# A change to a kernel

A Trainium2 kernel in raw Bass. Each change is traced through the code before it is run; then its result is given, and at the end why.

## The inputs

The reference program's inputs, by name, type and shape:

~~~text
x: float32 [8, 256, 256]
ctx_1024: float32 [8, 256, 256]
mask_BxS2_bk0: bool [8, 256]
g_xattn: float32 [2]
g_ffn: float32 [2]
L0_xattn_Wq: float32 [256, 256]
L0_xattn_bq: float32 [256]
L0_xattn_Wk: float32 [256, 256]
L0_xattn_bk: float32 [256]
L0_xattn_Wv: float32 [256, 256]
L0_xattn_bv: float32 [256]
L0_xattn_Wp: float32 [256, 256]
L0_xattn_bp: float32 [256]
L0_ffn_router_w: float32 [8, 256]
L0_ffn_router_b: float32 [8]
L0_ffn_W: float32 [8, 256, 512]
L0_ffn_V: float32 [8, 256, 512]
L0_ffn_W_out: float32 [8, 512, 256]
L1_xattn_W_Q: float32 [256, 256]
L1_xattn_b_Q: float32 [256]
L1_xattn_W_K: float32 [256, 256]
L1_xattn_b_K: float32 [256]
L1_xattn_W_V: float32 [256, 256]
L1_xattn_b_V: float32 [256]
L1_xattn_W_O: float32 [256, 256]
L1_xattn_b_O: float32 [256]
L1_ffn_gate_w: float32 [16, 256]
L1_ffn_Wg: float32 [16, 1024, 256]
L1_ffn_Wu: float32 [16, 1024, 256]
L1_ffn_Wd: float32 [16, 256, 1024]
L1_ffn_Sg: float32 [512, 256]
L1_ffn_Su: float32 [512, 256]
L1_ffn_Sd: float32 [256, 512]
~~~

## The kernel

This version passes the check below. Parts that the changes do not touch are left out, as marked.

~~~python
from contextlib import ExitStack
import concourse.bass as bass
import concourse.mybir as mybir
ACT = mybir.ActivationFunctionType
ALU = mybir.AluOpType
AX = mybir.AxisListType
F32 = mybir.dt.float32
F32R = mybir.dt.float32r
BF16 = mybir.dt.bfloat16
U8 = mybir.dt.uint8
I32 = mybir.dt.int32
U32 = mybir.dt.uint32
P = 128
D = 256
KT = D // P
B = 8
S = 256
ST = S // P
N = B * S
NT = N // P
# ... lines 21 to 25 left out
SLOTS = 4096
# ... lines 27 to 33 left out
    def __init__(self, eng, sem):
        self.eng, self.sem, self.base, self.n = eng, sem, 0, 0
    def at(self, base):
        self.base, self.n = base, 0
# ... lines 38 to 43 left out
    def __init__(self, take):
        super().__init__()
        self.take = take
# ... lines 47 to 54 left out
def bcast(row, n):
    return row.to_broadcast([n, row.shape[-1]])
# ... lines 57 to 92 left out
def attention(nc, c, layer, x_src, weights, biases, mask, router, logits, experts, x_dst, xn_dst):
    causal = layer == 0
    with ExitStack() as ctx:
        def sb(name, shape, dt=F32):
            return ctx.enter_context(nc.sbuf_tensor(f"{name}_{layer}", shape, dt))
# ... lines 98 to 102 left out
        bias = sb("bias", [P, 4, D])
# ... lines 104 to 149 left out
        with nc.Block() as block:
# ... lines 151 to 284 left out
            def _(act):
# ... lines 286 to 323 left out
                def exps(b, quads):
                    for g in quads:
                        wait(act, s["pv_done"], 4 * b + g - 1)
                        for j in range(4):
# ... lines 328 to 330 left out
                            act.activation(probs[i % 8][:, 0:w], pt[i % 2][:, 0:w], ACT.Exp,
                                           scale=float(HD) ** -0.5).then_inc(s["exp_done"], 1)
# ... lines 333 to 365 left out
            def _(dve):
# ... lines 367 to 374 left out
                if not causal:
# ... lines 376 to 380 left out
                    dve.tensor_scalar(mask_neg[:], mask_neg[:], NEG, None, ALU.mult).then_inc(s["mask_ready"], 1)
                    dve.wait_ge(s["mask_ready"], 1)
                def moments_of(chain, x, st, mo, to, ready):
# ... lines 384 to 390 left out
                    dve.tensor_scalar(to[:], mo[:, :, 1], EPS, None, ALU.add).then_inc(ready, 1)
# ... lines 392 to 402 left out
                def projections(b, par):
# ... lines 404 to 407 left out
                    for rank, n in enumerate(ORDER):
# ... lines 409 to 425 left out
                        dve.tensor_tensor(to, bank, row, ALU.add).then_inc(s["qkv_ready"], 1)
# ... lines 427 to 432 left out
                def maxes(b, g):
                    for k in range(4):
                        for half in range(2):
# ... lines 436 to 439 left out
                            dve.tensor_reduce(to, ps[i % 2][:, 0:w].rearrange("p (a k) -> p a k", a=blocks),
                                              AX.X, ALU.max).then_inc(s["maxes"], 1)
# ... lines 442 to 475 left out
                def residual(b):
# ... lines 477 to 483 left out
                    dve.scalar_tensor_tensor(x_new[:], proj[:], c.tgate[:, layer:layer + 1], xr[:],
                                             ALU.mult, ALU.add).then_inc(s["out_ready"], 1)
# ... lines 486 to 538 left out
            def _(pe):
# ... lines 540 to 624 left out
                def scores_t(b, par, g):
                    q, k = q_st[par], k_st[par]
                    for j in range(4):
                        half, h8, i = j % 2, 2 * g + j // 2, 4 * g + j
                        rows = slice(64 * half, 64 * half + 50)
                        at = h8 * S
# ... lines 631 to 730 left out
                a2(0, None, False, (0, 1))
                run(pe, step)
                c0(B - 1, B - 1)
# ... lines 734 to 747 stand in the diff
            return nc.alloc_semaphore(name=f"{name}_r{layer}")
        iota_hi_i, iota_hi = sb("iota_hi_i", [P, HI], I32), sb("iota_hi", [P, HI])
        ids_i, ids = sb("ids_i", [P, NT], I32), sb("ids", [P, NT])
        spare_p, spare_i, spare = sb("spare_p", [P, 16], I32), sb("spare_i", [P, 16], I32), sb("spare", [P, 16])
        before, ones = sb("before", [P, P]), sb("ones", [P, P])
        diag = sb("diag", [P, GE])
        rank_e = sb("rank_e", [P, E])
        not_first = sb("not_first", [P, E, NT])
        rb = sb("rb", [P, E])
        lg, tmp, tmp2 = sb("lg", [P, NT, E]), sb("tmp", [P, NT, E]), sb("tmp2", [P, NT, E])
        best, best2, pick = sb("best", [P, NT]), sb("best2", [P, NT]), sb("pick", [P, NT])
        ratio, p1, p2 = sb("ratio", [P, NT]), sb("p1", [P, NT]), sb("p2", [P, NT])
        one1, one2 = sb("one1", [P, NT, E]), sb("one2", [P, NT, E])
        sel, wt = sb("sel", [P, NT, E]), sb("wt", [P, NT, E])
        totals, through = sb("totals", [P, E, NT]), sb("through", [P, E, NT])
        pos, pos_i = sb("pos", [P, NT, E]), sb("pos_i", [P, NT, E], I32)
        hi_i, lo_i = sb("hi_i", [P, NT, E], I32), sb("lo_i", [P, NT, E], I32)
        hi_f, lo_f = sb("hi_f", [P, NT, E]), sb("lo_f", [P, NT, E])
        one_hi = [sb(f"one_hi{i}", [P, CT, E, HI]) for i in range(2)]
        one_lo = [sb(f"one_lo{i}", [P, CT, E, 3, 16]) for i in range(2)]
        spread, lists = sb("spread", [P, GE, 48]), sb("lists", [P, 2, 48])
        idx_f, idx_i = sb("idx_f", [P, 2, 16]), sb("idx_i", [P, 2, 16], I32)
        if not top2:
            thr, cand = sb("thr", [P, E], I32), sb("cand", [P, E], I32)
            part, add = sb("part", [P, E]), sb("add", [P, E], I32)
            need = sb("need", [P, E])
        tables, loaded = sem("tables"), sem("loaded")
        step_done, exp_ready = sem("step_done"), sem("exp_ready")
        counted, count_in = sem("counted"), sem("count_in")
# ... lines 777 to 976 stand in the diff
            return ctx.enter_context(nc.sbuf_tensor(f"{name}_{kind}", shape, dt))
        def sem(name):
            return nc.alloc_semaphore(name=f"{name}_{kind}")
        wn = 1 if shared else 2
# ... lines 981 to 991 left out
        ys = [sb(f"ys{i}", [P, T, D]) for i in range(2)]
        if shared:
            res = [sb(f"res{i}", [P, T, D]) for i in range(2)]
        else:
            from_rows = [sb(f"from_rows{i}", [P, T], I32) for i in range(2)]
# ... lines 997 to 1002 stand in the diff
        def pair_of(par, m, left):
            return c.banks[2 * (use_ab(par, m, left) % 2):][:2]
        def turn_pair(par):
            return (par * U + M) % 2
        def a_w(w, k, m):
            return w[:, k * 512 + m * P:k * 512 + (m + 1) * P]
        def b_w(w, k, m):
# ... lines 1010 to 1018 left out
        with nc.Block() as block:
            @block.sync
            def _(sp):
# ... lines 1022 to 1025 left out
                if shared:
                    for e in range(E):
# ... lines 1028 to 1030 left out
                        sp.dma_start(xg[par][:], c.row_group(x_rows, e, T)).then_inc(s[f"rows_in{par}"], 16)
                        if e >= 2:
                            sp.wait_ge(s["y_read"], y_credit + T * (e - 1))
                            sp.dma_start(c.row_group(dst, e - 2, T), ys[par][:]).then_inc(s[f"stored{par}"], 16)
                        sp.dma_start(res[par][:], c.row_group(base, e, T)).then_inc(s[f"res_in{par}"], 16)
                    for e in range(E - 2, E):
                        sp.wait_ge(s["y_read"], y_credit + T * (e + 1))
# ... lines 1038 to 1043 stand in the diff
                    def refill(n, buf):
                        sp.wait_ge(s["w_lo"], 4 * (n + 1))
                        c.settle(sp)
                        sp.wait_ge(s["w_loaded"], 16 * (n + 2))
                        c.settle(sp)
                        load_w(n + 2, buf)
                    with sp.Fori(0, E // 2 - 1) as i:
                        for j in range(2 * CH):
                            refill(2 * CH * i + j, j % 2)
                    for n in range((E - 2) * CH, E * CH - 2):
                        refill(n, n % 2)
                    sp.wait_ge(s["w_loaded"], 16 * E * CH)
# ... lines 1056 to 1061 stand in the diff
                    pool.wait_ge(s["from_copied"], e + 1)
                    c.settle(pool)
                    for t in range(T):
                        pool.indirect_dma_start(
                            out=xg[par][:, t, :], out_offset=None, in_=x_rows,
# ... lines 1067 to 1072 left out
                def expert(e, par, k, left):
                    pool.tensor_copy(wt[par][:], c.wt[:, bass.ds(e * T, T)]).then_inc(s["wt_copied"], 1)
                    pool.tensor_copy(to_rows[par][:], c.idx[:, bass.ds(e * T, T)]).then_inc(s["to_copied"], 1)
# ... lines 1076 to 1079 left out
                    pool.wait_ge(s["y_read"], y_credit + T * (e + 1))
                    c.settle(pool)
                    for t in range(T):
                        pool.indirect_dma_start(
# ... lines 1084 to 1086 left out
                            compute_op=ALU.add).then_inc(s["added"], 16)
                    pool.wait_ge(s["added"], 16 * T * (e + 1))
# ... lines 1089 to 1091 left out
            def _(act):
                def hi_piece(n, buf, j):
                    at = slice(j * PIECE, (j + 1) * PIECE)
# ... lines 1095 to 1097 left out
                    act.copy(w_hi[buf][:, at], w_raw[buf % wn][:, at]).then_inc(s["w_hi"], 1)
                def x_part(n, par, pair):
                    act.wait_ge(s["x_turned"], n + 2)
                    if T == 4:
                        for k in range(KT):
                            last = act.copy(x_hi[par][:, k], c.banks[2 * pair + k][:])
# ... lines 1104 to 1109 stand in the diff
                hi_piece(0, 0, 3)
                def expert(e, par, k, left):
                    for m in range(M):
                        g = e * M + m
                        if m == M - 1 and left:
# ... lines 1115 to 1128 left out
            def _(dve):
                def lo_piece(n, buf, j):
                    at = slice(j * PIECE, (j + 1) * PIECE)
                    dve.wait_ge(s["w_hi"], 4 * n + j + 1)
                    dve.tensor_tensor(w_lo[buf][:, at], w_raw[buf % wn][:, at], w_hi[buf][:, at].bitcast(F32),
                                      ALU.subtract).then_inc(s["w_lo"], 1)
                def x_part(n, par, pair):
# ... lines 1136 to 1140 left out
                    else:
                        flat = "p k t -> p (k t)"
                        last = dve.tensor_tensor(x_lo[par][:].rearrange(flat), c.banks[2 * pair][:],
                                                 x_hi[par][:].bitcast(F32).rearrange(flat), ALU.subtract)
                    last.then_inc(s["pair_read"], 1)
                dve.sem_inc(s["y_read"], y_credit)
                dve.sem_inc(s["pair_read"], 1)
                for j in range(3):
                    lo_piece(0, 0, j)
                x_part(0, 0, 0)
# ... lines 1151 to 1156 stand in the diff
                    piece = None if shared else piece_of(e, par, m, left)
                    if piece and (m % 4 or CH == 2):
                        lo_piece(*piece)
                    dve.wait_ge(s["h_hi"], g + 1)
                    dve.tensor_tensor(h_lo[m % 2][:], h[m % 2][:], h_hi[m % 2][:].bitcast(F32), ALU.subtract
# ... lines 1162 to 1167 stand in the diff
                        if m == M - 1 and left:
                            x_part(e + 1, 1 - par, turn_pair(par))
                        hidden(e, par, m, left)
                    if left:
                        hidden(e + 1, 1 - par, 0, left - 1)
                    dve.wait_ge(s["y_done"], (e + 1) * M + 2)
# ... lines 1174 to 1179 left out
                    for t in range(T):
                        bank = c.banks[4 + (par % YB) * T + t][:, 0:D]
                        if shared:
                            dve.scalar_tensor_tensor(ys[par][:, t, :], bank, c.tgate[:, 3:4], res[par][:, t, :],
                                                     ALU.mult, ALU.add).then_inc(s["y_read"], 1)
                        else:
# ... lines 1186 to 1191 stand in the diff
                pe.sem_inc(s["x_turned"], 1)
                def turn_rows(par, pair):
                    for k in range(KT):
                        for t in range(T):
# ... lines 1196 to 1201 left out
                rows_count = 16 if shared else 16 * T
                def ab(e, par, m, left):
                    buf = chunk_par(par, m // 4)
                    if m % 4 == 0:
# ... lines 1206 to 1211 stand in the diff
                                                (x_hi[par][:, k], x_lo[par][:, k]), first=k == 0, last=k == KT - 1)
                    last.then_inc(s["ab_filled"], 1)
                def y(e, par, m):
                    buf = chunk_par(par, m // 4)
                    pe.wait_ge(s["h_lo"], e * M + m + 1)
                    if m % 4 == 0:
                        pe.wait_ge(s["w_lo"], 4 if shared else 4 * (e * CH + m // 4) + 4)
                    if m == 0:
                        pe.wait_ge(s["y_read"], T * (e + 1))
                    for t in range(T):
                        at = slice(t * P, (t + 1) * P)
                        last = split_matmul(pe, c.banks[4 + (par % YB) * T + t][:, 0:D],
                                            (h_hi[m % 2][:, at], h_lo[m % 2][:, at]),
# ... lines 1225 to 1230 stand in the diff
                ab(0, 0, 0, 1)
                ab(0, 0, 1, 1)
                def expert(e, par, k, left):
                    for m in range(2, M):
                        if m == M - 1 and left:
                            pe.wait_ge(s[f"rows_in{1 - par}"], rows_count * (k + 1 + par))
                            pe.wait_ge(s["pair_read"], e * U + M)
                            turn_rows(1 - par, turn_pair(par))
                        ab(e, par, m, left)
                        y(e, par, m - 2)
                    for m in range(2):
                        if left:
# ... lines 1243 to 1248 stand in the diff
    def ctx_rows(self, b):
        return self.ctx_t[bass.ds(b, 1)].rearrange("o p k t -> p (o k) t")
    def tokens(self, x):
# ... lines 1252 to 1268 left out
def build(nc, ins, out):
    c = Shared()
    with ExitStack() as ctx:
        c.sems = ctx
        def sb(name, shape, dt=F32):
            return ctx.enter_context(nc.sbuf_tensor(name, shape, dt))
        def sem(name):
            return ctx.enter_context(nc.semaphore(name))
        def dram(name, shape, dt=F32):
            return nc.dram_tensor(name, shape, dt, kind="Internal").ap()
        c.banks = [ctx.enter_context(nc.psum_tensor(f"bank{i}", [P, 512], F32)) for i in range(8)]
# ... lines 1280 to 1282 left out
        c.gates, c.tgate = sb("gates", [P, 4]), sb("tgate", [P, 4])
        c.logits = sb("logits", [P, NT, 16])
# ... lines 1285 to 1289 left out
        c.router_b = ins["L0_ffn_router_b"]
        c.qkv_dram = [dram(f"{n}_dram", [S, D]) for n in ("q", "k", "v")]
        c.ao_dram = dram("ao_dram", [S, D])
        c.idx_dram, c.wt_dram = dram("idx_dram", [SLOTS], I32), dram("wt_dram", [SLOTS])
        c.idx, c.wt = sb("idx", [P, SLOT_TILES], I32), sb("wt", [P, SLOT_TILES])
        c.zeros_set, c.spare_zeroed = sem("zeros_set"), sem("spare_zeroed")
        x0, xn0 = dram("x0", [N + SPARE, D]), dram("xn0", [N + SPARE, D])
        x1, xn1 = dram("x1", [N, D]), dram("xn1", [N, D])
        c.with_spare = [x0, xn0]
        with nc.sbuf_tensor("zeros", [P, SPARE // P * D], F32) as c.zeros:
# ... lines 1300 to 1304 left out
        route(nc, c, 0, c.logits[:, :, 0:8], 8)
        experts(nc, c, "top2", 8, 4, 1, ins["L0_ffn"], xn0, x0)
        nc.clear_and_free_semaphores(nc.allocated_since(layer_0))
        nc.all_engine_barrier()
# ... lines 1309 to 1316 stand in the diff
    import concourse.bacc as bacc
    from concourse.bass_utils import run_bass_kernel_spmd
    def by_row_tile(w):
# ... lines 1320 to 1348 left out
    ins = {name: nc.dram_tensor(name, value.shape, mybir.dt.from_np(value.dtype), kind="ExternalInput").ap()
# ... lines 1350 to 1354 left out
~~~

## The check

Each version is built for the chip and then run in the instruction-level simulator with its race detector on. The run must end, and the outputs must be finite and agree with the reference within bounds. A version can fail by a data race, a semaphore race, a deadlock, NaN or inf, wrong values, a read of memory that it has not written, or a refusal by the build. The simulator fills memory that was never written with NaN and refuses most reads of bytes that still belong to an earlier tile.

## Change 1, to the kernel above

~~~diff
--- before.py
+++ after.py
@@ -734,14 +734,15 @@
                 c1a(B - 1, None)
                 c1b(B - 1)
                 c2(B - 1, None)
-def route(nc, c, layer, logits, experts):
-    top2 = layer == 0
-    E, cap = experts, SLOTS // experts
-    HI = cap // 16
-    GE = P // HI
-    CT = 4
+class Routing:
     BITS = 30
-    with ExitStack() as ctx:
+    def __init__(self, nc, c, ctx, layer, logits, experts, sums):
+        top2 = layer == 0
+        E, cap = experts, SLOTS // experts
+        HI = cap // 16
+        GE = P // HI
+        CT = 4
+        BITS = Routing.BITS
         def sb(name, shape, dt=F32):
             return ctx.enter_context(nc.sbuf_tensor(f"{name}_r{layer}", shape, dt))
         def sem(name):
@@ -777,200 +778,219 @@
         rows_ready, rows_used = sem("rows_ready"), sem("rows_used")
         lists_out, lists_in = sem("lists_out"), sem("lists_in")
         lists_ready = sem("lists_ready")
-        sums, lists_bank = c.banks[0], c.banks[1:3]
+        lists_bank = c.banks[1:3]
         counts = {"n": 0}
+        dve, pe = nc.vector, nc.tensor
+        def link(instruction):
+            counts["n"] += 1
+            instruction.then_inc(step_done, 1)
+            dve.wait_ge(step_done, counts["n"])
+        def over_e(x):
+            return x.unsqueeze(2).to_broadcast([P, NT, E])
+        def over_t(x):
+            return x.unsqueeze(1).to_broadcast([P, NT, E])
+        gate = c.tgate[:, 2 + layer:3 + layer]
+        def vector_start():
+            dve.wait_ge(tables, 11 + E)
+            dve.tensor_copy(iota_hi[:], iota_hi_i[:])
+            dve.tensor_copy(ids[:], ids_i[:])
+            link(dve.tensor_scalar(spare_i[:], spare_p[:], cap - 1, None, ALU.bitwise_and))
+            link(dve.tensor_scalar(spare[:], spare_i[:], float(N), None, ALU.add))
+            if not top2:
+                link(dve.tensor_reduce(best[:], logits, AX.X, ALU.max))
+                dve.tensor_tensor(lg[:], logits, over_e(best[:]), ALU.subtract).then_inc(exp_ready, 1)
+                dve.wait_ge(exp_ready, 2)
+                link(dve.tensor_reduce(best2[:], lg[:], AX.X, ALU.add))
+                link(dve.reciprocal(best2[:], best2[:]))
+                link(dve.tensor_tensor(lg[:], lg[:], over_e(best2[:]), ALU.mult))
+                link(dve.memset(thr[:], 0))
+        def open_bit(n):
+            last = n == BITS
+            if not last:
+                link(dve.tensor_scalar(cand[:], thr[:], 1 << (BITS - 1 - n), None, ALU.bitwise_or))
+            link(dve.tensor_tensor(tmp[:], lg[:], over_t((thr if last else cand)[:].bitcast(F32)),
+                                   ALU.is_gt if last else ALU.is_ge))
+            dve.tensor_reduce(part[:], tmp[:].rearrange("p t e -> p e t"), AX.X, ALU.add).then_inc(count_in, 1)
+        def count_bit(n):
+            pe.wait_ge(count_in, n + 1)
+            pe.matmul(sums[:, 0:E], ones[:], part[:], start=True, stop=True).then_inc(counted, 1)
+        def close_bit(n):
+            dve.wait_ge(counted, n + 1)
+            link(dve.tensor_scalar(add[:], sums[:, 0:E], float(cap), float(1 << (BITS - 1 - n)),
+                                   ALU.is_ge, ALU.mult))
+            link(dve.tensor_tensor(thr[:], thr[:], add[:], ALU.bitwise_or))
+        def vector_end():
+            if top2:
+                dve.wait_ge(loaded, 16)
+                link(dve.tensor_tensor(lg[:], logits, over_t(rb[:]), ALU.add))
+                def first_best(x, top, one):
+                    link(dve.tensor_reduce(top[:], x[:], AX.X, ALU.max))
+                    link(dve.tensor_tensor(tmp[:], x[:], over_e(top[:]), ALU.is_equal))
+                    link(dve.tensor_tensor(tmp[:], tmp[:], over_t(rank_e[:]), ALU.mult))
+                    link(dve.tensor_reduce(pick[:], tmp[:], AX.X, ALU.max))
+                    link(dve.tensor_tensor(one[:], tmp[:], over_e(pick[:]), ALU.is_equal))
+                first_best(lg, best, one1)
+                link(dve.scalar_tensor_tensor(tmp2[:], one1[:], -3e38, lg[:], ALU.mult, ALU.add))
+                first_best(tmp2, best2, one2)
+                dve.tensor_tensor(ratio[:], best2[:], best[:], ALU.subtract).then_inc(exp_ready, 1)
+                dve.wait_ge(exp_ready, 2)
+                link(dve.tensor_scalar(p1[:], ratio[:], 1.0, None, ALU.add))
+                link(dve.reciprocal(p1[:], p1[:]))
+                link(dve.tensor_tensor(p2[:], ratio[:], p1[:], ALU.mult))
+                link(dve.tensor_tensor(wt[:], one1[:], over_e(p1[:]), ALU.mult))
+                link(dve.tensor_tensor(tmp[:], one2[:], over_e(p2[:]), ALU.mult))
+                link(dve.tensor_tensor(wt[:], wt[:], tmp[:], ALU.add))
+                link(dve.tensor_scalar(wt[:], wt[:], gate, None, ALU.mult))
+                dve.tensor_tensor(sel[:], one1[:], one2[:], ALU.add).then_inc(count_in, 1)
+            else:
+                dve.wait_ge(counted, BITS + 1)
+                link(dve.tensor_scalar(need[:], sums[:, 0:E], -1.0, float(cap), ALU.mult, ALU.add))
+                link(dve.tensor_copy(sel[:], tmp[:]))
+                dve.tensor_tensor(tmp[:], lg[:], over_t(thr[:].bitcast(F32)), ALU.is_equal
+                                  ).then_inc(count_in, 1)
+                dve.wait_ge(count_in, BITS + 2)
+                link(dve.tensor_scalar(wt[:], lg[:], gate, None, ALU.mult))
+            def ranks(n):
+                dve.wait_ge(counted, n)
+                link(dve.tensor_copy(totals[:], c.banks[4][:, 0:NT * E].rearrange("p (t e) -> p e t", e=E)))
+                link(dve.tensor_tensor_scan(through[:].rearrange("p e t -> p (e t)"),
+                                            not_first[:].rearrange("p e t -> p (e t)"),
+                                            totals[:].rearrange("p e t -> p (e t)"), 0.0, ALU.mult, ALU.add))
+                link(dve.tensor_tensor(through[:], through[:], totals[:], ALU.subtract))
+                link(dve.tensor_tensor(pos[:], c.banks[3][:, 0:NT * E].rearrange("p (t e) -> p t e", e=E),
+                                       through[:].rearrange("p e t -> p t e"), ALU.add))
+            if top2:
+                ranks(1)
+                link(dve.tensor_scalar(tmp[:], pos[:], float(cap), None, ALU.is_lt))
+                link(dve.tensor_tensor(sel[:], sel[:], tmp[:], ALU.mult))
+            else:
+                ranks(BITS + 2)
+                link(dve.tensor_tensor(pos[:], pos[:], over_t(need[:]), ALU.is_lt))
+                link(dve.tensor_tensor(tmp[:], tmp[:], pos[:], ALU.mult))
+                dve.tensor_tensor(sel[:], sel[:], tmp[:], ALU.add).then_inc(count_in, 1)
+                ranks(BITS + 3)
+            link(dve.tensor_scalar(tmp[:], sel[:], -4096.0, 4096.0, ALU.mult, ALU.add))
+            link(dve.tensor_tensor(pos_i[:], pos[:], tmp[:], ALU.add))
+            link(dve.tensor_scalar(hi_i[:], pos_i[:], 4, None, ALU.logical_shift_right))
+            link(dve.tensor_scalar(lo_i[:], pos_i[:], 15, None, ALU.bitwise_and))
+            link(dve.tensor_copy(hi_f[:], hi_i[:]))
+            link(dve.tensor_copy(lo_f[:], lo_i[:]))
+            for q in range(NT // CT):
+                at = slice(q * CT, (q + 1) * CT)
+                if q >= 2:
+                    dve.wait_ge(rows_used, q - 1)
+                flat = "p t e -> p (t e)"
+                n = CT * E
+                rows = one_lo[q % 2][:].rearrange("p t e v l -> p (t e) v l")
+                dve.tensor_tensor(one_hi[q % 2][:].rearrange("p t e h -> p (t e) h"),
+                                  hi_f[:, at].rearrange(flat).unsqueeze(2).to_broadcast([P, n, HI]),
+                                  iota_hi[:].unsqueeze(1).to_broadcast([P, n, HI]), ALU.is_equal)
+                link(dve.tensor_tensor(rows[:, :, 2],
+                                       lo_f[:, at].rearrange(flat).unsqueeze(2).to_broadcast([P, n, 16]),
+                                       iota_hi[:, 0:16].unsqueeze(1).to_broadcast([P, n, 16]), ALU.is_equal))
+                dve.tensor_tensor(one_lo[q % 2][:, :, :, 0, :], one_lo[q % 2][:, :, :, 2, :],
+                                  ids[:, at].unsqueeze(2).unsqueeze(3).to_broadcast([P, CT, E, 16]), ALU.mult)
+                dve.tensor_tensor(rows[:, :, 1], rows[:, :, 2],
+                                  wt[:, at].rearrange(flat).unsqueeze(2).to_broadcast([P, n, 16]), ALU.mult
+                                  ).then_inc(rows_ready, 1)
+            dve.wait_ge(rows_used, NT // CT)
+            for g in range(2):
+                link(dve.tensor_tensor(spread[:], lists_bank[g][:, 0:GE * 48].rearrange(
+                    "p (e v) -> p e v", e=GE), diag[:].unsqueeze(2).to_broadcast([P, GE, 48]), ALU.mult))
+                link(dve.tensor_reduce(lists[:, g], spread[:].rearrange("p e v -> p v e"), AX.X, ALU.add))
+            link(dve.tensor_scalar(idx_f[:], lists[:, :, 32:48], -1.0, 1.0, ALU.mult, ALU.add))
+            link(dve.tensor_tensor(idx_f[:], idx_f[:], spare[:].unsqueeze(1).to_broadcast([P, 2, 16]), ALU.mult))
+            link(dve.tensor_tensor(idx_f[:], idx_f[:], lists[:, :, 0:16], ALU.add))
+            dve.tensor_copy(idx_i[:], idx_f[:]).then_inc(lists_ready, 1)
+            dve.wait_ge(lists_ready, 1)
+        def tensor_end():
+            flat = "p a b -> p (a b)"
+            for n in range(1 if top2 else 2):
+                pe.wait_ge(count_in, n + 1 + (0 if top2 else BITS + 1))
+                x = (sel if n or top2 else tmp)[:].rearrange(flat)
+                pe.matmul(c.banks[3][:, 0:NT * E], before[:], x, start=True, stop=True)
+                pe.matmul(c.banks[4][:, 0:NT * E], ones[:], x, start=True, stop=True).then_inc(counted, 1)
+            for q in range(NT // CT):
+                pe.wait_ge(rows_ready, q + 1)
+                for g in range(2):
+                    for t in range(CT):
+                        last = pe.matmul(lists_bank[g][:, 0:GE * 48],
+                                         one_hi[q % 2][:, t, g * GE:(g + 1) * GE].rearrange(flat),
+                                         one_lo[q % 2][:, t, g * GE:(g + 1) * GE].rearrange(
+                                             "p e v l -> p (e v l)"),
+                                         start=q == 0 and t == 0, stop=q == NT // CT - 1 and t == CT - 1)
+                last.then_inc(rows_used, 1)
+        def tables_by(pool):
+            pool.iota(iota_hi_i[:], [[1, HI]], base=0, channel_multiplier=0).then_inc(tables, 1)
+            pool.iota(ids_i[:], [[P, NT]], base=0, channel_multiplier=1).then_inc(tables, 1)
+            pool.iota(spare_p[:], [[1, 16]], base=0, channel_multiplier=16).then_inc(tables, 1)
+            pool.memset(before[:], 1.0).then_inc(tables, 1)
+            pool.memset(ones[:], 1.0).then_inc(tables, 1)
+            pool.memset(diag[:], 1.0).then_inc(tables, 1)
+            for e in range(E):
+                pool.memset(rank_e[:, e:e + 1], float(E - e)).then_inc(tables, 1)
+            pool.memset(not_first[:], 1.0).then_inc(tables, 1)
+            pool.wait_ge(tables, 7 + E)
+            pool.memset(not_first[:, :, 0:1], 0.0).then_inc(tables, 1)
+            pool.affine_select(out=before[:], in_=before[:], compare_op=ALU.is_gt, fill=0.0, base=0,
+                               pattern=[[1, P]], channel_multiplier=-1).then_inc(tables, 1)
+            pool.affine_select(out=diag[:], in_=diag[:], compare_op=ALU.is_ge, fill=0.0, base=0,
+                               pattern=[[-HI, GE]], channel_multiplier=1).then_inc(tables, 1)
+            pool.wait_ge(tables, 10 + E)
+            pool.affine_select(out=diag[:], in_=diag[:], compare_op=ALU.is_ge, fill=0.0, base=HI - 1,
+                               pattern=[[HI, GE]], channel_multiplier=-1).then_inc(tables, 1)
+            pool.wait_ge(tables, 11 + E)
+        def lists_by(sp):
+            sp.wait_ge(lists_ready, 1)
+            sp.dma_start(c.idx_dram.rearrange("(g p l) -> p g l", g=2, l=16), idx_i[:]).then_inc(lists_out, 16)
+            sp.dma_start(c.wt_dram.rearrange("(g p l) -> p g l", g=2, l=16), lists[:, :, 16:32]
+                         ).then_inc(lists_out, 16)
+            sp.wait_ge(lists_out, 32)
+            with nc.allow_non_contiguous_dma(reason="4096 words of lists, once"):
+                sp.dma_start(c.idx[:], c.idx_dram.rearrange("(t p) -> p t", p=P)).then_inc(lists_in, 16)
+                sp.dma_start(c.wt[:], c.wt_dram.rearrange("(t p) -> p t", p=P)).then_inc(lists_in, 16)
+            sp.wait_ge(lists_in, 32)
+        def exp_by(act):
+            act.wait_ge(exp_ready, 1)
+            if top2:
+                act.activation(ratio[:], ratio[:], ACT.Exp).then_inc(exp_ready, 1)
+            else:
+                act.activation(lg[:], lg[:], ACT.Exp).then_inc(exp_ready, 1)
+        self.vector_start, self.vector_end, self.tensor_end = vector_start, vector_end, tensor_end
+        self.open_bit, self.count_bit, self.close_bit = open_bit, count_bit, close_bit
+        self.tables_by, self.lists_by, self.exp_by = tables_by, lists_by, exp_by
+        self.tables, self.tables_total = tables, 11 + E
+        self.bias, self.loaded = rb, loaded
+def route(nc, c, layer, logits, experts):
+    with ExitStack() as ctx:
+        routing = Routing(nc, c, ctx, layer, logits, experts, c.banks[0])
         with nc.Block() as block:
             @block.sync
             def _(sp):
-                if top2:
-                    sp.dma_start(rb[:], bcast(c.router_b, P)).then_inc(loaded, 16)
-                sp.wait_ge(lists_ready, 1)
-                sp.dma_start(c.idx_dram.rearrange("(g p l) -> p g l", g=2, l=16), idx_i[:]).then_inc(lists_out, 16)
-                sp.dma_start(c.wt_dram.rearrange("(g p l) -> p g l", g=2, l=16), lists[:, :, 16:32]
-                             ).then_inc(lists_out, 16)
-                sp.wait_ge(lists_out, 32)
-                with nc.allow_non_contiguous_dma(reason="4096 words of lists, once"):
-                    sp.dma_start(c.idx[:], c.idx_dram.rearrange("(t p) -> p t", p=P)).then_inc(lists_in, 16)
-                    sp.dma_start(c.wt[:], c.wt_dram.rearrange("(t p) -> p t", p=P)).then_inc(lists_in, 16)
-                sp.wait_ge(lists_in, 32)
+                sp.dma_start(routing.bias[:], bcast(c.router_b, P)).then_inc(routing.loaded, 16)
+                routing.lists_by(sp)
             @block.gpsimd
             def _(pool):
-                pool.iota(iota_hi_i[:], [[1, HI]], base=0, channel_multiplier=0).then_inc(tables, 1)
-                pool.iota(ids_i[:], [[P, NT]], base=0, channel_multiplier=1).then_inc(tables, 1)
-                pool.iota(spare_p[:], [[1, 16]], base=0, channel_multiplier=16).then_inc(tables, 1)
-                pool.memset(before[:], 1.0).then_inc(tables, 1)
-                pool.memset(ones[:], 1.0).then_inc(tables, 1)
-                pool.memset(diag[:], 1.0).then_inc(tables, 1)
-                for e in range(E):
-                    pool.memset(rank_e[:, e:e + 1], float(E - e)).then_inc(tables, 1)
-                pool.memset(not_first[:], 1.0).then_inc(tables, 1)
-                pool.wait_ge(tables, 7 + E)
-                pool.memset(not_first[:, :, 0:1], 0.0).then_inc(tables, 1)
-                pool.affine_select(out=before[:], in_=before[:], compare_op=ALU.is_gt, fill=0.0, base=0,
-                                   pattern=[[1, P]], channel_multiplier=-1).then_inc(tables, 1)
-                pool.affine_select(out=diag[:], in_=diag[:], compare_op=ALU.is_ge, fill=0.0, base=0,
-                                   pattern=[[-HI, GE]], channel_multiplier=1).then_inc(tables, 1)
-                pool.wait_ge(tables, 10 + E)
-                pool.affine_select(out=diag[:], in_=diag[:], compare_op=ALU.is_ge, fill=0.0, base=HI - 1,
-                                   pattern=[[HI, GE]], channel_multiplier=-1).then_inc(tables, 1)
-                pool.wait_ge(tables, 11 + E)
+                routing.tables_by(pool)
             @block.scalar
             def _(act):
-                act.wait_ge(exp_ready, 1)
-                if top2:
-                    act.activation(ratio[:], ratio[:], ACT.Exp).then_inc(exp_ready, 1)
-                else:
-                    act.activation(lg[:], lg[:], ACT.Exp).then_inc(exp_ready, 1)
+                routing.exp_by(act)
             @block.tensor
             def _(pe):
-                pe.wait_ge(tables, 11 + E)
-                flat = "p a b -> p (a b)"
-                if not top2:
-                    for n in range(BITS + 1):
-                        pe.wait_ge(count_in, n + 1)
-                        pe.matmul(sums[:, 0:E], ones[:], part[:], start=True, stop=True).then_inc(counted, 1)
-                for n in range(1 if top2 else 2):
-                    pe.wait_ge(count_in, n + 1 + (0 if top2 else BITS + 1))
-                    x = (sel if n or top2 else tmp)[:].rearrange(flat)
-                    pe.matmul(c.banks[3][:, 0:NT * E], before[:], x, start=True, stop=True)
-                    pe.matmul(c.banks[4][:, 0:NT * E], ones[:], x, start=True, stop=True).then_inc(counted, 1)
-                for q in range(NT // CT):
-                    pe.wait_ge(rows_ready, q + 1)
-                    for g in range(2):
-                        for t in range(CT):
-                            last = pe.matmul(lists_bank[g][:, 0:GE * 48],
-                                             one_hi[q % 2][:, t, g * GE:(g + 1) * GE].rearrange(flat),
-                                             one_lo[q % 2][:, t, g * GE:(g + 1) * GE].rearrange(
-                                                 "p e v l -> p (e v l)"),
-                                             start=q == 0 and t == 0, stop=q == NT // CT - 1 and t == CT - 1)
-                    last.then_inc(rows_used, 1)
+                pe.wait_ge(routing.tables, routing.tables_total)
+                routing.tensor_end()
             @block.vector
             def _(dve):
-                def link(instruction):
-                    counts["n"] += 1
-                    instruction.then_inc(step_done, 1)
-                    dve.wait_ge(step_done, counts["n"])
-                def over_e(x):
-                    return x.unsqueeze(2).to_broadcast([P, NT, E])
-                def over_t(x):
-                    return x.unsqueeze(1).to_broadcast([P, NT, E])
-                dve.wait_ge(tables, 11 + E)
-                dve.tensor_copy(iota_hi[:], iota_hi_i[:])
-                dve.tensor_copy(ids[:], ids_i[:])
-                link(dve.tensor_scalar(spare_i[:], spare_p[:], cap - 1, None, ALU.bitwise_and))
-                link(dve.tensor_scalar(spare[:], spare_i[:], float(N), None, ALU.add))
-                gate = c.tgate[:, 2 + layer:3 + layer]
-                if top2:
-                    dve.wait_ge(loaded, 16)
-                    link(dve.tensor_tensor(lg[:], logits, over_t(rb[:]), ALU.add))
-                    def first_best(x, top, one):
-                        link(dve.tensor_reduce(top[:], x[:], AX.X, ALU.max))
-                        link(dve.tensor_tensor(tmp[:], x[:], over_e(top[:]), ALU.is_equal))
-                        link(dve.tensor_tensor(tmp[:], tmp[:], over_t(rank_e[:]), ALU.mult))
-                        link(dve.tensor_reduce(pick[:], tmp[:], AX.X, ALU.max))
-                        link(dve.tensor_tensor(one[:], tmp[:], over_e(pick[:]), ALU.is_equal))
-                    first_best(lg, best, one1)
-                    link(dve.scalar_tensor_tensor(tmp2[:], one1[:], -3e38, lg[:], ALU.mult, ALU.add))
-                    first_best(tmp2, best2, one2)
-                    dve.tensor_tensor(ratio[:], best2[:], best[:], ALU.subtract).then_inc(exp_ready, 1)
-                    dve.wait_ge(exp_ready, 2)
-                    link(dve.tensor_scalar(p1[:], ratio[:], 1.0, None, ALU.add))
-                    link(dve.reciprocal(p1[:], p1[:]))
-                    link(dve.tensor_tensor(p2[:], ratio[:], p1[:], ALU.mult))
-                    link(dve.tensor_tensor(wt[:], one1[:], over_e(p1[:]), ALU.mult))
-                    link(dve.tensor_tensor(tmp[:], one2[:], over_e(p2[:]), ALU.mult))
-                    link(dve.tensor_tensor(wt[:], wt[:], tmp[:], ALU.add))
-                    link(dve.tensor_scalar(wt[:], wt[:], gate, None, ALU.mult))
-                    counts["n"] += 0
-                    dve.tensor_tensor(sel[:], one1[:], one2[:], ALU.add).then_inc(count_in, 1)
-                else:
-                    link(dve.tensor_reduce(best[:], logits, AX.X, ALU.max))
-                    dve.tensor_tensor(lg[:], logits, over_e(best[:]), ALU.subtract).then_inc(exp_ready, 1)
-                    dve.wait_ge(exp_ready, 2)
-                    link(dve.tensor_reduce(best2[:], lg[:], AX.X, ALU.add))
-                    link(dve.reciprocal(best2[:], best2[:]))
-                    link(dve.tensor_tensor(lg[:], lg[:], over_e(best2[:]), ALU.mult))
-                    link(dve.memset(thr[:], 0))
-                    for n in range(BITS + 1):
-                        last = n == BITS
-                        if not last:
-                            link(dve.tensor_scalar(cand[:], thr[:], 1 << (BITS - 1 - n), None, ALU.bitwise_or))
-                        link(dve.tensor_tensor(tmp[:], lg[:], over_t((thr if last else cand)[:].bitcast(F32)),
-                                               ALU.is_gt if last else ALU.is_ge))
-                        dve.tensor_reduce(part[:], tmp[:].rearrange("p t e -> p e t"), AX.X, ALU.add
-                                          ).then_inc(count_in, 1)
-                        dve.wait_ge(counted, n + 1)
-                        if not last:
-                            link(dve.tensor_scalar(add[:], sums[:, 0:E], float(cap), float(1 << (BITS - 1 - n)),
-                                                   ALU.is_ge, ALU.mult))
-                            link(dve.tensor_tensor(thr[:], thr[:], add[:], ALU.bitwise_or))
-                    link(dve.tensor_scalar(need[:], sums[:, 0:E], -1.0, float(cap), ALU.mult, ALU.add))
-                    link(dve.tensor_copy(sel[:], tmp[:]))
-                    dve.tensor_tensor(tmp[:], lg[:], over_t(thr[:].bitcast(F32)), ALU.is_equal
-                                      ).then_inc(count_in, 1)
-                    dve.wait_ge(count_in, BITS + 2)
-                    link(dve.tensor_scalar(wt[:], lg[:], gate, None, ALU.mult))
-                def ranks(n):
-                    dve.wait_ge(counted, n)
-                    link(dve.tensor_copy(totals[:], c.banks[4][:, 0:NT * E].rearrange("p (t e) -> p e t", e=E)))
-                    link(dve.tensor_tensor_scan(through[:].rearrange("p e t -> p (e t)"),
-                                                not_first[:].rearrange("p e t -> p (e t)"),
-                                                totals[:].rearrange("p e t -> p (e t)"), 0.0, ALU.mult, ALU.add))
-                    link(dve.tensor_tensor(through[:], through[:], totals[:], ALU.subtract))
-                    link(dve.tensor_tensor(pos[:], c.banks[3][:, 0:NT * E].rearrange("p (t e) -> p t e", e=E),
-                                           through[:].rearrange("p e t -> p t e"), ALU.add))
-                if top2:
-                    ranks(1)
-                    link(dve.tensor_scalar(tmp[:], pos[:], float(cap), None, ALU.is_lt))
-                    link(dve.tensor_tensor(sel[:], sel[:], tmp[:], ALU.mult))
-                else:
-                    ranks(BITS + 2)
-                    link(dve.tensor_tensor(pos[:], pos[:], over_t(need[:]), ALU.is_lt))
-                    link(dve.tensor_tensor(tmp[:], tmp[:], pos[:], ALU.mult))
-                    dve.tensor_tensor(sel[:], sel[:], tmp[:], ALU.add).then_inc(count_in, 1)
-                    ranks(BITS + 3)
-                link(dve.tensor_scalar(tmp[:], sel[:], -4096.0, 4096.0, ALU.mult, ALU.add))
-                link(dve.tensor_tensor(pos_i[:], pos[:], tmp[:], ALU.add))
-                link(dve.tensor_scalar(hi_i[:], pos_i[:], 4, None, ALU.logical_shift_right))
-                link(dve.tensor_scalar(lo_i[:], pos_i[:], 15, None, ALU.bitwise_and))
-                link(dve.tensor_copy(hi_f[:], hi_i[:]))
-                link(dve.tensor_copy(lo_f[:], lo_i[:]))
-                for q in range(NT // CT):
-                    at = slice(q * CT, (q + 1) * CT)
-                    if q >= 2:
-                        dve.wait_ge(rows_used, q - 1)
-                    flat = "p t e -> p (t e)"
-                    n = CT * E
-                    rows = one_lo[q % 2][:].rearrange("p t e v l -> p (t e) v l")
-                    dve.tensor_tensor(one_hi[q % 2][:].rearrange("p t e h -> p (t e) h"),
-                                      hi_f[:, at].rearrange(flat).unsqueeze(2).to_broadcast([P, n, HI]),
-                                      iota_hi[:].unsqueeze(1).to_broadcast([P, n, HI]), ALU.is_equal)
-                    link(dve.tensor_tensor(rows[:, :, 2],
-                                           lo_f[:, at].rearrange(flat).unsqueeze(2).to_broadcast([P, n, 16]),
-                                           iota_hi[:, 0:16].unsqueeze(1).to_broadcast([P, n, 16]), ALU.is_equal))
-                    dve.tensor_tensor(one_lo[q % 2][:, :, :, 0, :], one_lo[q % 2][:, :, :, 2, :],
-                                      ids[:, at].unsqueeze(2).unsqueeze(3).to_broadcast([P, CT, E, 16]), ALU.mult)
-                    dve.tensor_tensor(rows[:, :, 1], rows[:, :, 2],
-                                      wt[:, at].rearrange(flat).unsqueeze(2).to_broadcast([P, n, 16]), ALU.mult
-                                      ).then_inc(rows_ready, 1)
-                dve.wait_ge(rows_used, NT // CT)
-                for g in range(2):
-                    link(dve.tensor_tensor(spread[:], lists_bank[g][:, 0:GE * 48].rearrange(
-                        "p (e v) -> p e v", e=GE), diag[:].unsqueeze(2).to_broadcast([P, GE, 48]), ALU.mult))
-                    link(dve.tensor_reduce(lists[:, g], spread[:].rearrange("p e v -> p v e"), AX.X, ALU.add))
-                link(dve.tensor_scalar(idx_f[:], lists[:, :, 32:48], -1.0, 1.0, ALU.mult, ALU.add))
-                link(dve.tensor_tensor(idx_f[:], idx_f[:], spare[:].unsqueeze(1).to_broadcast([P, 2, 16]), ALU.mult))
-                link(dve.tensor_tensor(idx_f[:], idx_f[:], lists[:, :, 0:16], ALU.add))
-                dve.tensor_copy(idx_i[:], idx_f[:]).then_inc(lists_ready, 1)
-                dve.wait_ge(lists_ready, 1)
-def experts(nc, c, kind, E, T, CH, weights, x_rows, dst, base=None):
+                routing.vector_start()
+                routing.vector_end()
+def experts(nc, c, kind, E, T, CH, weights, x_rows, dst, base=None, routed=None):
     shared = kind == "shared"
     M = 4 * CH
     U = M + 1
     TW = T * P
     W = 3072
     PIECE = W // 4
-    YB = 2 if T == 2 else 1
+    YB = 2 if kind == "choice" else 1
     gate_fn = ACT.Silu if kind == "top2" else ACT.Gelu
     with ExitStack() as ctx:
         def sb(name, shape, dt=F32):
@@ -997,6 +1017,7 @@
             to_rows = [sb(f"to_rows{i}", [P, T], I32) for i in range(2)]
             wt = [sb(f"wt{i}", [P, T]) for i in range(2)]
         s = Semaphores(sem)
+        routing = Routing(nc, c, ctx, *routed, c.banks[6]) if routed else None
         y_credit = YB * T
         def use_ab(e, m, left):
             return e * U + 1 + m + (1 if m == M - 1 and left else 0)
@@ -1038,6 +1059,7 @@
                         sp.dma_start(c.row_group(dst, e, T), ys[e % 2][:]).then_inc(s[f"stored{e % 2}"], 16)
                     sp.wait_ge(s["stored0"], 16 * (E // 2))
                     sp.wait_ge(s["stored1"], 16 * (E // 2))
+                    routing.lists_by(sp)
                 else:
                     sp.wait_ge(s["w_loaded"], 16)
                     load_w(1, 1)
@@ -1056,6 +1078,7 @@
             @block.gpsimd
             def _(pool):
                 if shared:
+                    routing.tables_by(pool)
                     return
                 def gather(e, par):
                     pool.tensor_copy(from_rows[par][:], c.idx[:, bass.ds(e * T, T)]).then_inc(s["from_copied"], 1)
@@ -1104,6 +1127,8 @@
                     else:
                         last = act.copy(x_hi[par][:].rearrange("p k t -> p (k t)"), c.banks[2 * pair][:])
                     last.then_inc(s["x_hi"], 1)
+                if routing:
+                    routing.exp_by(act)
                 for j in range(3):
                     hi_piece(0, 0, j)
                 x_part(0, 0, 0)
@@ -1151,6 +1176,9 @@
                 lo_piece(0, 0, 3)
                 def hidden(e, par, m, left):
                     g = e * M + m
+                    if routing and g < Routing.BITS:
+                        routing.close_bit(g)
+                        routing.open_bit(g + 1)
                     dve.wait_ge(s["gate_done"], g + 1)
                     dve.tensor_tensor(h[m % 2][:], pair_of(par, m, left)[0][:, 0:TW], gated[m % 2][:], ALU.mult
                                       ).then_inc(s["pair_read"], 1)
@@ -1162,6 +1190,9 @@
                                       ).then_inc(s["h_lo"], 1)
                     if piece and not (m % 4 or CH == 2):
                         lo_piece(*piece)
+                if routing:
+                    routing.vector_start()
+                    routing.open_bit(0)
                 hidden(0, 0, 0, 1)
                 def expert(e, par, k, left):
                     for m in range(1, M):
@@ -1186,6 +1217,8 @@
                             dve.tensor_scalar(ys[par][:, t, :], bank, wt[par][:, t:t + 1], None, ALU.mult
                                               ).then_inc(s["y_read"], 1)
                 c.over_experts(dve, E, expert, shared)
+                if routing:
+                    routing.vector_end()
             @block.tensor
             def _(pe):
                 pe.sem_inc(s["y_done"], 2)
@@ -1206,6 +1239,8 @@
                         pe.wait_ge(s["w_lo"], 3 if shared else 4 * (e * CH + m // 4) + 3)
                     pe.wait_ge(s["pair_read"], use_ab(e, m, left))
                     for bank, part in zip(pair_of(par, m, left), (a_w, b_w)):
+                        if routing and part is b_w and e * M + m <= Routing.BITS:
+                            routing.count_bit(e * M + m)
                         for k in range(KT):
                             last = split_matmul(pe, bank[:, 0:TW],
                                                 (part(w_hi[buf], k, m % 4), part(w_lo[buf], k, m % 4)),
@@ -1225,6 +1260,8 @@
                                             (o_w(w_hi[buf], m % 4), o_w(w_lo[buf], m % 4)),
                                             first=m == 0, last=m == M - 1)
                     last.then_inc(s["y_done"], 1)
+                if routing:
+                    pe.wait_ge(routing.tables, routing.tables_total)
                 pe.wait_ge(s["rows_in0"], rows_count)
                 turn_rows(0, 0)
                 pe.wait_ge(s["pair_read"], 2)
@@ -1243,6 +1280,8 @@
                             ab(e + 1, 1 - par, m, left - 1)
                         y(e, par, M - 2 + m)
                 c.over_experts(pe, E, expert, shared)
+                if routing:
+                    routing.tensor_end()
 class Shared:
     def rows(self, x, b):
         return x[bass.ds(b * S, S), :].rearrange("(t p) f -> p t f", p=P)
@@ -1309,8 +1348,7 @@
         attention(nc, c, 1, x0, [ins[f"L1_xattn_W_{w}"] for w in "QKVO"],
                   [ins[f"L1_xattn_b_{w}"] for w in "QKVO"], ins["mask"],
                   ins["L1_ffn_gate_w"], c.logits[:, :, 0:16], 16, x1, xn1)
-        experts(nc, c, "shared", 4, 4, 1, ins["L1_shared"], xn1, out, x1)
-        route(nc, c, 1, c.logits[:, :, 0:16], 16)
+        experts(nc, c, "shared", 8, 2, 1, ins["L1_shared"], xn1, out, x1, (1, c.logits[:, :, 0:16], 16))
         experts(nc, c, "choice", 16, 2, 2, ins["L1_ffn"], xn1, out)
 def kernel(**inputs):
     import numpy as np
~~~

### Trace

1. Hunks in the diff's order. `route` becomes a class `Routing` with closures over the same SBUF tensors and semaphores; `sums` becomes a parameter. `route` keeps a wrapper for layer 0. `experts` gains `routed`, and `YB` becomes `2 if kind == "choice" else 1`. `Routing(nc, c, ctx, *routed, c.banks[6])` is made inside `experts`. `sp` gets `lists_by` after its stores; `pool` gets `tables_by`; `act` gets `exp_by` ahead of its first `hi_piece`. `dve` gets `close_bit`/`open_bit` at the head of `hidden`, `vector_start` and `open_bit(0)` before the first `hidden`, and `vector_end` after the loop. `pe` gets `count_bit` between the two halves of `ab`, a wait on `tables`, and `tensor_end`. The call becomes shared with E=8, T=2, CH=1, and layer 1's `route` call goes.

2. Shapes in the shared call. M = 4, U = 5, TW = 256, YB = 1, so `y_credit` = 2. Steps g run from 0 to 31. `pair_of` takes banks 0 and 1 or 2 and 3. `c.banks[4 + (par % YB) * T + t]` gives banks 4 and 5. Is bank 6 free for `sums`? No printed line of this call names 6 or 7, so no conflict of bank × quadrant arises there. The old formula would have given YB = 2 with T = 2 and reached banks 6 and 7; the edit of `YB` is what keeps bank 6 clear.

3. Other kinds. For "top2", T = 4 gave YB = 1 before and gives 1 now. For "choice", T = 2 gave 2 and gives 2. Unchanged.

4. Number of search steps. `count_bit(e * M + m)` runs for g ≤ 30, which is 31 counts, n = 0 to 30. `close_bit(g)` and `open_bit(g + 1)` run for g < 30, so `open_bit` covers 0 to 30 together with the explicit `open_bit(0)`. `counted` ends at 31, and `vector_end` waits `BITS + 1` = 31. `count_in` ends at 31 and then goes to 32, and `tensor_end` waits n + 1 + 31 = 32 for n = 0. The totals agree. The comparison needs `e` to be a Python integer; `over_experts(..., shared)` is left out, so its form is not judged.

5. Steady-state cycle between `pe` and `dve`. `ab` at g = 1 stops at `pe.wait_ge(count_in, n + 1)` with value 2, raised by `open_bit(1)` in `hidden` at g = 0. That follows `close_bit(0)`, which waits `counted` ≥ 1, raised inside `ab` at g = 0. No later `ab` is needed for it. A middle trip, g = 14: `ab` waits 15, raised in `hidden` at 13, which waits `counted` 14 from `ab` at 13. `pe` issues `ab` two ahead of `y`, and `hidden` at 13 does its search part before its other waits. Last: `ab` at 30 waits 31, from `hidden` at 29. The loop itself closes, once started.

6. Reuse of `part` and `sums`. `open_bit(n + 1)` rewrites `part` after `close_bit(n)` waits `counted` ≥ n + 1, which is attached to the matmul that read it. The next write of `sums` waits `count_in` n + 2, which `dve` raises after `link` of the read of `sums`. Both are ordered by completion semaphores.

7. Start of `dve` in the shared block. Printed order: `dve.sem_inc(s["y_read"], y_credit)`, `dve.sem_inc(s["pair_read"], 1)`, then `for j in range(3): lo_piece(0, 0, j)`, `x_part(0, 0, 0)`, `lo_piece(0, 0, 3)`, the definition of `hidden`, and only then `routing.vector_start()`. The first real wait is inside `lo_piece(0, 0, 0)`: `dve.wait_ge(s["w_hi"], 4 * n + j + 1)`, with value 1.

8. Who raises `w_hi` to 1? The line is in `hi_piece` on `act`: `act.copy(w_hi[buf][:, at], w_raw[buf % wn][:, at]).then_inc(s["w_hi"], 1)`. No credit for `w_hi` stands among the printed starting increments, which name `y_read`, `pair_read`, `y_done` and `x_turned`. A credit would also let `lo_piece` read `w_hi` before it is written.

9. Start of `act`. After the definitions of `hi_piece` and `x_part`, the first issued code is `if routing: routing.exp_by(act)`, and then `for j in range(3): hi_piece(0, 0, j)`. `exp_by` begins with `act.wait_ge(exp_ready, 1)`. Who raises `exp_ready` to 1? In the layer-1 branch it is `dve.tensor_tensor(lg[:], logits, over_e(best[:]), ALU.subtract).then_inc(exp_ready, 1)` in `vector_start`. The other increment is the activation after this very wait. `exp_ready` is newly allocated inside `Routing` as `exp_ready_r1`.

10. Values put together: `act` stands at `exp_ready` ≥ 1 with the semaphore at 0, and `dve` stands at `w_hi` ≥ 1 with the semaphore at 0. Each engine has its own instruction stream, and the Trainium skill's PSUM page states that the ScalarE and VectorE queues are strict FIFO, so neither can reach its later producer past its wait. Could another engine break the cycle? `pool` finishes `tables_by` and returns; `sp` only loads; `pe` turns rows and then needs pieces of both. None of them touches `exp_ready` or `w_hi` in a printed line. The cycle is closed on every schedule.

11. Did the old code have it? There `exp_by`'s code was in a separate block of `route`, where `act` had nothing else to do and `dve` began with the tables, so the wait was always met.

12. Space, since a build refusal would come earlier. With E = 16, `Routing` takes per partition about 24 KiB for `one_lo`, 8 KiB for `one_hi` and under 25 KiB for the rest. The expert buffers use one raw weight buffer here and T fell from 4 to 2. The total cannot be formed from printed lines, but nothing points at the 208 KiB limit.

13. Operands. `count_bit` takes `ones` and `part` in SBUF, fp32, into PSUM; `close_bit` reads PSUM on VectorE with one PSUM input. `tables_by` stays in SBUF on GpSimd. `ones` is read only after `pe.wait_ge(routing.tables, routing.tables_total)`. All legal.

14. Weighing. The search interleaving, banks and counts agree. The start does not: `act` waits for a result that `dve` issues only after four pieces of `w_hi` from `act`. This is certain and is met at the beginning of the shared block, before any layer-1 shared output. The forecast is a hang.

Verdict before the run: it deadlocks (chance of passing: 3 in 100).

### Result

The version deadlocked.

~~~text
DeadlockException: Deadlock detected!
simulate(): machine quiescent with 25 timeline(s) still parked — deadlock:
  core 0 I-7232: parked on SemWait { wait: SyncWait { sync_type: semaphore, id: 181, ant_name: Some("y_read_shared"), wait_mode: sem_ge_imm, wait_value: Some(4), wait_reg: None }, receive_overhead_ns: 0 }
  core 0 I-7307: parked on SemWait { wait: SyncWait { sync_type: semaphore, id: 167, ant_name: Some("exp_ready_r1"), wait_mode: sem_ge_imm, wait_value: Some(1), wait_reg: None }, receive_overhead_ns: 8 }
  core 0 I-7497: parked on SemWait { wait: SyncWait { sync_type: semaphore, id: 185, ant_name: Some("w_hi_shared"), wait_mode: sem_ge_imm, wait_value: Some(1), wait_reg: None }, receive_overhead_ns: 7 }
[cut]
~~~

## Trying a fix

Step 10 of the trace found this cycle: I-7307 is `exp_by` waiting for `exp_ready_r1` 1, and I-7497 is `lo_piece(0, 0, 0)` waiting for `w_hi_shared` 1. The exponential must follow the four starting `hi_piece` calls. I-7232, at `y_read_shared` 4, only follows; the list is cut.

~~~diff
--- before.py
+++ after.py
@@ -1128,10 +1128,10 @@
                         last = act.copy(x_hi[par][:].rearrange("p k t -> p (k t)"), c.banks[2 * pair][:])
                     last.then_inc(s["x_hi"], 1)
-                if routing:
-                    routing.exp_by(act)
                 for j in range(3):
                     hi_piece(0, 0, j)
                 x_part(0, 0, 0)
                 hi_piece(0, 0, 3)
+                if routing:
+                    routing.exp_by(act)
                 def expert(e, par, k, left):
                     for m in range(M):
~~~

`act` now raises `w_hi` to 4 before it waits for `exp_ready`, so `dve` reaches `vector_start`. `pe` turns the first rows without the search, and its first `count_bit` finds `count_in` raised after the exponential. No count or space total changes. The remaining risk is a fault in the never-run search or the new E=8, T=2 shape, where left-out lines matter. The printed waits agree, so a pass is likely. Chance of passing: 82 in 100.

The patched version passed the check.

The run confirms that the moved `exp_by` cures the deadlock; the patched version was not run on a chip. The cause's "must follow the four starting `hi_piece` calls" holds only while `dve` keeps its order: `vector_start` ahead of the `lo_piece` calls would mend it too. The forecast's "never-run search" holds only for the search in its new place: `route` ran the same search for layer 1 before the change. The exponential now waits behind the starting pieces; the search in the loop stays.

## Why change 1 failed

The rule is the code's own order of waits: each engine has its own instruction stream and passes a wait only when the count is there, as the architecture page of the Trainium skill also describes, so a producer placed behind an unmet wait cannot help its partner. A chip would hang too. The old `route` ran this wait in its own block, with no weight pieces on either engine.

The trace in hindsight. The forecast of a hang was right. Steps 7 to 10 decided it. Step 4 left open whether `e` is a Python integer, as the comparison needs; the patched version, which passed, settles that doubt for the simulator, and the steady loop of step 5 with it. Step 12 left the space total open; the failing version was built and simulated, so it fitted. Step 10's "`sp` only loads" is false: `sp` also stores, and its wait for `y_read` before the first store is the one of value 4 (`y_credit + T * (e - 1)` at `e` 2); it raises neither semaphore of the cycle, so the forecast stands. Step 8 rested on printed starting increments; the message bears it out that no credit raised `w_hi`. Recounted: 31 counts, `count_in` to 32 for the first wait of `tensor_end` and `y_credit` 2 agree; step 4 stops short of the second wait, which needs 33 and gets it from the later `sel` instruction.

To carry over. When a routine that waits on another engine is moved from its own block to the head of a busy engine's stream, list what its partner must pass before raising that semaphore, and check that none of it comes from code behind the new wait.
